# A change to a kernel

A Trainium2 kernel in raw Bass. Each change is traced through the code before it is run; then its result is given, and at the end why.

## The inputs

From the reference program:

~~~python
kernel_name = 'mk_sandwich_d1_jaxref_r2_b403cd'
_drawn_inputs = setup_inputs
def setup_inputs(seed: int=0):
    np.random.seed(seed)
    _w = jnp.asarray
    def _L0_attn_setup():
        import jax, jax.numpy as jnp
        import numpy as np
        H = 16
        W = 64
        NEG = -1000000000.0
        def _neighborhood(t, nb):
            tp = jnp.pad(t, ((0, 0), (W, W), (0, 0), (0, 0)))
            idx = jnp.arange(nb)[:, None] * W + jnp.arange(3 * W)[None, :]
            return tp[:, idx]
        key = jax.random.key(seed)
        k0, k1, k2 = jax.random.split(key, 3)
        B, N, C = (2, 2048, 512)
        x = jax.random.normal(k0, (B, N, C), dtype=jnp.float32)
        w_qkv = jax.random.normal(k1, (C, 3 * C), dtype=jnp.float32) * 0.02
        w_out = jax.random.normal(k2, (C, C), dtype=jnp.float32) * 0.02
        b_out = jnp.zeros((C,), dtype=jnp.float32)
        return {'x': x, 'w_qkv': w_qkv, 'w_out': w_out, 'b_out': b_out}
    _L0_attn_in = _L0_attn_setup()
    def _L0_ffn_setup():
        import jax, jax.numpy as jnp
        import numpy as np
        B, N, D = (4, 1024, 512)
        SPARSITY = 0.01
        key = jax.random.key(seed)
        k1, k2, k3 = jax.random.split(key, 3)
        x = jax.random.normal(k1, (B, N, D), dtype=jnp.float32)
        spatial = jax.random.normal(k2, (D, D), dtype=jnp.float32) * 0.02
        freq = jnp.fft.fft(spatial, axis=-1)
        k = int(D * SPARSITY)
        mag = jnp.abs(freq)
        kth = jax.lax.top_k(mag, k)[0][:, -1:]
        w_sparse = jnp.where(mag >= kth, freq, 0.0 + 0j)
        bias = jax.random.normal(k3, (D,), dtype=jnp.float32) * 0.01
        return {'x': x, 'w_freq_real': jnp.real(w_sparse).astype(jnp.float32), 'w_freq_imag': jnp.imag(w_sparse).astype(jnp.float32), 'bias': bias}
    _L0_ffn_in = _L0_ffn_setup()
    _d = {'L0_attn_x': _L0_attn_in['x'], 'L0_attn_w_qkv': _L0_attn_in['w_qkv'], 'L0_attn_w_out': _L0_attn_in['w_out'], 'L0_attn_b_out': _L0_attn_in['b_out'], 'L0_ffn_w_freq_real': _L0_ffn_in['w_freq_real'], 'L0_ffn_w_freq_imag': _L0_ffn_in['w_freq_imag'], 'L0_ffn_bias': _L0_ffn_in['bias']}
    _x0 = _d['L0_attn_x']
    _d['L0_attn_x'] = jax.random.normal(jax.random.fold_in(jax.random.key(seed), 1), (2, 8192, 512), dtype=_x0.dtype)
    del _x0
    return _d
def setup_inputs(seed=0):
    import zlib
    import numpy as np
    out = dict(_drawn_inputs(seed))
    spreads = {'L0_attn_b_out': (0.0, 0.1)}
    factors = {'L0_ffn_bias': 8.0}
    for name, (base, spread) in spreads.items():
        noise = np.random.default_rng([zlib.crc32(name.encode()), seed]).standard_normal(out[name].shape)
        drawn = base * np.exp(spread * noise) if base else spread * noise
        out[name] = jnp.asarray(drawn.astype(out[name].dtype))
    for name, factor in factors.items():
        out[name] = (out[name] * factor).astype(out[name].dtype)
    return out
~~~

## The kernel

This version passes the check below. Parts that the changes do not touch are left out, as marked.

~~~python
import numpy as np
import concourse.bass as bass
from concourse import mybir
from contextlib import ExitStack
F32 = mybir.dt.float32
F32R = mybir.dt.float32r
BF16 = mybir.dt.bfloat16
ACT = mybir.ActivationFunctionType
ALU = mybir.AluOpType
AX = mybir.AxisListType
P = 128
BATCH, SEQ, D = 2, 8192, 512
HEADS, WIN = 16, 64
DH = D // HEADS
SCALE = float(DH) ** -0.5
HALF = WIN // 2
TOK = BATCH * SEQ
KT = D // P
CHUNK = 512
NCHUNK = TOK // CHUNK
CPB = SEQ // CHUNK
TILES = CHUNK // P
SPAN = CHUNK + 2 * HALF
PSEQ = SEQ + 2 * HALF
NGLOB = SEQ // WIN
GROUPS = HEADS // 4
# ... lines 27 to 35 stand in the diff
    def banned(key, query):
        ok = (key - query >= 0) & (key - query <= WIN - 1)
        return np.where(ok, 0.0, NEG).astype(np.float32)
    part = np.arange(P)[:, None]
    return banned(np.arange(P + WIN)[None, :], part)
# ... lines 41 to 64 stand in the diff
        ve = [sb(f"ve{u}", [P, TILES], F32) for u in range(2)]
        rstd = [sb(f"rstd{u}", [P, TILES], F32) for u in range(2)]
        mhalf = sb("mhalf_a", [P, TILES], F32)
        pt = [ctx.enter_context(nc.psum_tensor(f"pt{i}", [P, KT, P], F32)) for i in range(2)]
        po = [ctx.enter_context(nc.psum_tensor(f"po{i}", [P, D], F32)) for i in range(6)]
# ... lines 70 to 78 left out
        bn_done, aggr_done = sem("bn_done"), sem("aggr_done")
        ve_done, rstd_done = sem("ve_done"), sem("rstd_done")
# ... lines 81 to 88 stand in the diff
                eng.wait_ge(s, c * per + off)
        def chunks(eng, body, first):
            first()
            for c in range(2):
                body(c, c, 2)
            with eng.Fori(1, NCHUNK // 2 - 1) as pair:
                for u in range(2):
                    body(pair * 2 + u, u, 2)
            body(NCHUNK - 2, 0, 1)
            body(NCHUNK - 1, 1, 0)
        with nc.Block() as block:
            @block.sync
            def _(sp):
# ... lines 102 to 127 left out
                def body(c, u, follow):
# ... lines 129 to 134 left out
                    for src, qd, kd in ((o_hi[u], q_hi_d, k_hi_d), (o_lo[u], q_lo_d, k_lo_d)):
                        sp.dma_start(qd.rearrange("(a p) n -> p a n", p=P)[:, :, bass.ds(c * CHUNK, CHUNK)],
                                     src[:, 0:KT, :].bitcast(F32)).then_inc(stored[u], 16)
                        sp.dma_start(kd.rearrange("(a p) n -> p a n", p=P)[:, :, bass.ds(pad_at, CHUNK)],
                                     src[:, KT:NOUT, :].bitcast(F32)).then_inc(stored[u], 16)
                    sp.dma_start(v_d[bass.ds(pad_at, CHUNK), :].rearrange("(t p) d -> p t d", p=P),
                                 o_v[u][:]).then_inc(stored[u], 16)
# ... lines 142 to 162 stand in the diff
                pool.memset(negs[:], NEG).then_inc(inited, 1)
                pool.memset(mhalf[:], -0.5).then_inc(inited, 1)
                pool.wait_ge(inited, 3)
                def rstds(c, u):
                    pool.wait_ge(aggr_done, c * TILES + TILES)
                    pool.sem_inc(held, 1)
                    pool.tensor_scalar(ve[u][:], mv[u][:, :, 1], EPS, None, ALU.add).then_inc(ve_done, 1)
                    pool.wait_ge(ve_done, c + 1)
                    pool.tensor_tensor(rstd[u][:], ve[u][:], mhalf[:], ALU.pow).then_inc(rstd_done, 1)
                def body(c, u, follow):
                    pool.wait_ge(ev_act, c * (NOUT + TILES) + NOUT)
                    pool.wait_ge(ev_dve, c * NOUT + NOUT)
                    for src, dst in ((o_hi[u], kg_hi), (o_lo[u], kg_lo)):
                        pool.tensor_copy(dst[:, :, bass.ds(c * (CHUNK // WIN), CHUNK // WIN)],
# ... lines 177 to 183 stand in the diff
                    part, kt = n // KT, n % KT
                    act.wait_ge(raw_loaded[n % TILES], 16 * (n // TILES + 1))
                    nc.scalar.activation(w_hi[:, kt, part * D:(part + 1) * D], w_raw[:, n % TILES, :], ACT.Copy).then_inc(w_hi_done, 1)
# ... lines 187 to 203 left out
                def first():
                    for n in range(KT):
                        piece(n)
                    for t in range(TILES):
                        t_evac(0, 0, t)
# ... lines 209 to 214 stand in the diff
                    part, kt = n // KT, n % KT
                    dve.wait_ge(w_hi_done, n + 1)
                    nc.vector.tensor_tensor(w_lo[:, kt, part * D:(part + 1) * D], w_raw[:, n % TILES, :],
                                            w_hi[:, kt, part * D:(part + 1) * D].bitcast(F32), ALU.subtract).then_inc(w_lo_done, 1)
# ... lines 219 to 239 left out
                def first():
                    for t in range(TILES):
                        stats(0, 0, t)
                    for t in range(TILES):
                        norm(0, 0, t)
                    for n in range(KT):
                        piece(n)
                    for t in range(TILES):
                        t_evac(0, 0, t)
                    for n in range(KT, 2 * KT):
                        piece(n)
                    for t in range(TILES):
                        stats(1, 1, t)
                def body(c, u, follow):
# ... lines 254 to 259 left out
                    for o in range(NOUT + TILES):
                        if follow and o % 3 == 2:
                            t_evac(c + 1, 1 - u, o // 3)
                        if o < NOUT:
                            dve.wait_ge(ev_act, c * (NOUT + TILES) + o + 1)
                            nc.vector.tensor_tensor(o_lo[u][:, o, :], po[o % 6][:], o_hi[u][:, o, :].bitcast(F32),
                                                    ALU.subtract).then_inc(ev_dve, 1)
                        if isinstance(c, int) and c == 0 and o < KT:
                            piece(2 * KT + o)
# ... lines 269 to 274 stand in the diff
                def transposes(c, u, t):
                    pe.wait_ge(xn_done, c * TILES + t + 1)
                    at_least(pe, t_lo, TILES, c, t - 1)
                    for k in range(KT):
                        last = nc.tensor.transpose(pt[t % 2][:, k, :], xb[u][:, t, k * P:(k + 1) * P], ident[:])
                    last.then_inc(t_done, 1)
                def body(c, u, follow):
                    pe.wait_ge(t_hi, c * TILES + TILES)
                    pe.wait_ge(t_lo, c * TILES + TILES)
                    for o in range(NOUT + TILES):
# ... lines 285 to 292 left out
                        for k in range(KT):
                            for n, (ha, wa) in enumerate(((ht_hi, w_hi), (ht_lo, w_hi), (ht_hi, w_lo))):
# ... lines 295 to 298 left out
                                else:
                                    t = o - NOUT
                                    last = nc.tensor.matmul(po[o % 6][:], ha[u][:, k, t * P:(t + 1) * P],
# ... lines 302 to 305 left out
                def first():
# ... lines 307 to 331 stand in the diff
        for r, (qd, kd, gd) in enumerate(((q_hi_d, k_hi_d, kg_hi_d), (q_hi_d, k_lo_d, kg_lo_d), (q_lo_d, k_hi_d, kg_hi_d))):
            dst = slice(r * DH, (r + 1) * DH)
            sp.dma_start(qs[dst, :, :].bitcast(F32),
                         qd[rows, :].rearrange("(h p) n -> p h n", p=DH)[:, :, c * CHUNK:(c + 1) * CHUNK]).then_inc(done, 16)
            sp.dma_start(ks[dst, :, 0:SPAN].bitcast(F32),
                         kd[rows, :].rearrange("(h p) n -> p h n", p=DH)[:, :, pad_at:pad_at + SPAN]).then_inc(done, 16)
            sp.dma_start(ks[dst, :, SPAN:KROW].bitcast(F32),
# ... lines 339 to 467 stand in the diff
        rs = [sb(f"rsb{s}", [P, TILES], F32) for s in range(3)]
        nm = [sb(f"nmb{s}", [P, TILES], F32) for s in range(3)]
        ps_max = pb("ps_max", [P, 3, 512])
        ps_sc = [pb(f"ps_sc{b}", [P, 512]) for b in range(2)]
# ... lines 472 to 475 left out
        m_loaded = [sem(f"m_loaded{g}") for g in range(GROUPS)]
# ... lines 477 to 479 left out
        sc_scored, sc_exped = sem("sc_scored"), sem("sc_exped")
# ... lines 481 to 496 left out
        def at_least(eng, s, n):
            if n > 0:
                eng.wait_ge(s, n)
# ... lines 500 to 529 left out
        UNITS = [(*it, hp) for it in ORDER if it[0] in ("loc", "glob", "last", "mt", "tr") for hp in range(1 + (it[0] == "loc"))]
# ... lines 531 to 537 left out
        with nc.Block() as block:
            @block.sync
            def _(sp):
                def load_values(c, g):
                    pad_at = c * CHUNK + (c // CPB) * (PSEQ - SEQ)
                    cols = slice(g * P, (g + 1) * P)
                    sp.dma_start(vw[g][:], v_d[pad_at:pad_at + CHUNK, cols].rearrange("(t p) d -> p t d", p=P)).then_inc(v_loaded[g], 16)
# ... lines 545 to 552 stand in the diff
                        row = s * CHUNK + i * P
                        sp.dma_start(xb[:, i, :], x.rearrange("b n d -> (b n) d")[row:row + P, :]).then_inc(x_loaded[i], 16)
                    if name == "pvgo" and s + GROUPS < STEPS:
                        sp.wait_ge(pvgo_done, s + 1)
                        load_values(s // GROUPS + 1, s % GROUPS)
                    if name == "glob" and i == 3 and s + GROUPS < STEPS:
                        sp.wait_ge(sc_scored, unit(s, "glob", 3) + 1)
                        stacks.load(sp, s // GROUPS + 1, s % GROUPS)
                    if name == "za":
                        sp.wait_ge(z_done, s * TILES + i + 1)
                        sp.dma_start(out.rearrange("b n d -> (b n) d")[s * CHUNK + i * P:s * CHUNK + (i + 1) * P, :],
                                     yb[:, i, :]).then_inc(y_stored[i], 16)
                for it in ORDER:
                    item(*it)
                for i in range(TILES):
# ... lines 568 to 573 stand in the diff
                    pool.tensor_scalar(ve[k][:, i:i + 1], mv[k][:, i, 1:2], EPS, None, ALU.add).then_inc(ve_done[k], 1)
                    pool.wait_ge(ve_done[k], n)
                    pool.tensor_tensor(rs[k][:, i:i + 1], ve[k][:, i:i + 1], mhalf[:], ALU.pow).then_inc(rs_done[k], 1)
# ... lines 577 to 579 left out
                def item(name, s, i):
# ... lines 581 to 610 left out
                    if name == "za":
                        pool.wait_ge(ln_done[2], n)
                        pool.tensor_tensor(yb[:, i, :], yb[:, i, :], xb[:, i, :], ALU.add).then_inc(z_done, 1)
                for it in ORDER:
                    item(*it)
# ... lines 616 to 621 stand in the diff
                def item(name, s, i):
                    if name == "loc":
                        at_least(act, pvl_done, 5 * (s - 1) + i + 1)
# ... lines 625 to 637 left out
                    if name == "glob":
# ... lines 639 to 641 left out
                        nc.scalar.activation(p_glob[:, i, :], ps_sc[n % 2][:], ACT.Exp, scale=SCALE).then_inc(sc_exped, 1)
                    if name == "mt":
                        n = unit(s, "mt", 0)
# ... lines 645 to 656 stand in the diff
                        nc.scalar.activation(o_loc[s % 2][:], ps_o[:], ACT.Copy).then_inc(o_copied, 1)
# ... lines 658 to 670 left out
                    if name == "z":
                        norm(2, s, i, yb[:, i, :], yb[:, i, :])
                for it in ORDER:
# ... lines 674 to 680 stand in the diff
                    dve.wait_ge(bn_done[k], n)
                    nc.vector.bn_aggr(mv[k][:, i, :], bn[k][:, i, :]).then_inc(aggr_done[k], 1)
                def item(name, s, i):
                    if name == "maxr":
                        u = 8 * s + i
                        tile, pair = i // 2, i % 2
                        low, high = max_banks(u)[2:]
                        if i == 0 and s > 1:
                            dve.wait_ge(sc_scored, unit(s - 2, "mt", 0) + 1)
# ... lines 690 to 697 stand in the diff
                        nc.vector.transpose(s_t[:], ps_s[:]).then_inc(sums_step, 1)
# ... lines 699 to 714 left out
                    if name == "otl":
                        dve.wait_ge(oth_done, s + 1)
                        nc.vector.tensor_tensor(ot_lo[:, s % GROUPS, :], o_loc[s % 2][:], ot_hi[:, s % GROUPS, :].bitcast(F32),
                                                ALU.subtract).then_inc(otl_done, 1)
# ... lines 719 to 724 stand in the diff
                        dve.wait_ge(y_added, n)
                        stats(0, s, i, yb[:, i, :])
# ... lines 727 to 738 left out
                    if name == "ffns":
                        dve.wait_ge(z_added, n)
                        stats(2, s, i, yb[:, i, :])
                for it in ORDER:
# ... lines 743 to 749 stand in the diff
                def both_keys(g, h, i):
                    at = h * KROW + i * P
                    local = ks_flat[g][0:ROWS_MAX, at:at + MW]
# ... lines 753 to 764 left out
                def item(name, s, i):
                    g = s % GROUPS
                    if name == "max":
# ... lines 768 to 777 left out
                        for b in (first, second):
                            last = nc.tensor.matmul(ps_max[:, b, 0:MW], ident_b[:], mask[:], start=False, stop=True, skip_group_check=True)
                        last.then_inc(max_scored, 1)
                    if name == "mt":
# ... lines 782 to 794 stand in the diff
                            n = unit(s, "loc", i, hp)
                            bank_free(n)
                            for h in range(2):
                                last = nc.tensor.matmul(ps_sc[n % 2][:, (h + 1) * MW - w:(h + 1) * MW],
# ... lines 799 to 870 left out
def build(nc, x, w_qkv, w_out, b_out, w_real, w_imag, b_ffn, dft_d, mask_d, ident_d, out):
    dram = lambda n, shape: nc.dram_tensor(n, shape, F32, kind="Internal").ap()
    q_hi_d, q_lo_d = dram("q_hi_d", (D, TOK)), dram("q_lo_d", (D, TOK))
    k_hi_d, k_lo_d = dram("k_hi_d", (D, BATCH * PSEQ)), dram("k_lo_d", (D, BATCH * PSEQ))
    v_d = dram("v_d", (BATCH * PSEQ, D))
# ... lines 876 to 896 stand in the diff
    from concourse.bass_utils import run_bass_kernel_spmd as run
# ... lines 898 to 908 left out
~~~

## The check

Each version is built for the chip and then run in the instruction-level simulator with its race detector on. The run must end, and the outputs must be finite and agree with the reference within bounds. A version can fail by a data race, a semaphore race, a deadlock, NaN or inf, wrong values, a read of memory that it has not written, or a refusal by the build. The simulator fills memory that was never written with NaN and refuses most reads of bytes that still belong to an earlier tile.

## Change 1, to the kernel above

~~~diff
--- before.py
+++ after.py
@@ -27,9 +27,10 @@
 ROWS_MAX = 3 * DH + 1
 ROWS_EXP = 3 * DH + 3
 KROW = SPAN + NGLOB
+EVEN, ODD = D // 2 + 1, D // 2 - 1
 PADS = 9 * BATCH
-CONST_MADE = 5 + 3 * GROUPS
-CONST_LOADS = 16 * (2 + 2 * GROUPS)
+CONST_MADE = 5
+EARLY = 2
 NEG = -1e30
 EPS = 1e-5
 def masks():
@@ -41,24 +42,26 @@
 def dft():
     n = np.arange(D)
     angle = 2.0 * np.pi * ((n[:, None] * n[None, :]) % D) / D
-    c, s = np.cos(angle), np.sin(angle)
-    return np.stack([c, s, c / D, -s / D]).astype(np.float32)
-def project_phase(nc, x, w_qkv, q_hi_d, q_lo_d, k_hi_d, k_lo_d, v_d, kg_hi_d, kg_lo_d, bias_d, ident_d,
-                  xb, v0, qk0, ident, w_real, w_imag, dft_d, spec_loaded, stores):
+    return np.stack([np.cos(angle), np.sin(angle)]).astype(np.float32)
+def project_phase(nc, x, w_qkv, q_hi_d, q_lo_d, k_hi_d, k_lo_d, v_d, kg_hi_d, kg_lo_d, bias_d, ident_d, mask_d,
+                  w_real, w_imag, dft_d, w_out, common, stacks):
     NOUT = 2 * KT
     PIECES = 3 * KT
     with ExitStack() as ctx:
         sb = lambda n, s, d: ctx.enter_context(nc.sbuf_tensor(n, s, d))
         sem = lambda n: ctx.enter_context(nc.semaphore(n))
+        xb, v0, qk0, ident, w_hi, w_lo = common.xb, common.v0, common.qk0, common.ident, common.w_hi, common.w_lo
+        ht_hi, ht_lo = common.ht_hi, common.ht_lo
         o_hi = [qk0, sb("o_hi1", [P, NOUT, CHUNK], F32R)]
-        o_lo = [sb(f"o_lo{u}", [P, NOUT, CHUNK], F32R) for u in range(2)]
+        o_lo = [common.o_lo0, sb("o_lo1", [P, NOUT, CHUNK], F32R)]
         o_v = [v0, sb("o_v1", [P, TILES, D], F32)]
         kg_hi = sb("kg_hi", [P, KT, BATCH * NGLOB], F32R)
         kg_lo = sb("kg_lo", [P, KT, BATCH * NGLOB], F32R)
-        ht_hi = [sb(f"ht_hi{u}", [P, KT, CHUNK], F32R) for u in range(2)]
-        ht_lo = [sb(f"ht_lo{u}", [P, KT, CHUNK], F32R) for u in range(2)]
-        w_hi = sb("w_hi", [P, KT, 3 * D], F32R)
-        w_lo = sb("w_lo", [P, KT, 3 * D], F32R)
+        at, bt = sb("at", [P, KT, D], F32), sb("bt", [P, KT, D], F32)
+        wr, wi = xb
+        cos, sin, wo = v0[:, :, 0:EVEN], qk0[:, 0:KT, 0:ODD].bitcast(F32), qk0[:, KT:2 * KT, :].bitcast(F32)
+        odd = v0[:, :, EVEN:EVEN + ODD], qk0[:, 0:KT, ODD:2 * ODD].bitcast(F32)
+        m_hi, m_lo, wo_hi, wo_lo = ht_hi[1], ht_lo[1], ht_hi[0], ht_lo[0]
         w_raw = o_v[1]
         bn = [sb(f"bn{u}", [P, TILES, 6], F32) for u in range(2)]
         mv = [sb(f"mv{u}", [P, TILES, 2], F32) for u in range(2)]
@@ -81,8 +84,13 @@
         xn_done = sem("xn_done")
         t_done, t_hi, t_lo = sem("t_done"), sem("t_hi"), sem("t_lo")
         mm_done, ev_act, ev_dve = sem("mm_done"), sem("ev_act"), sem("ev_dve")
-        stored, kg_stored, pads = stores
-        kg_copied = sem("kg_copied")
+        stored = [sem(f"stored{u}") for u in range(2)]
+        kg_copied, kg_stored, pads = sem("kg_copied"), sem("kg_stored"), sem("pads")
+        spec_loaded = [sem(f"spec_loaded{k}") for k in range(2)]
+        spec_mm, odd_copied, spec_sum = sem("spec_mm"), sem("odd_copied"), sem("spec_sum")
+        m_scaled, row_made = sem("m_scaled"), sem("row_made")
+        m_sum, split_hi, split_lo = sem("m_sum"), sem("split_hi"), sem("split_lo")
+        banks = [*(p[:].rearrange("p a n -> p (a n)") for p in pt), *(p[:] for p in po)]
         x_v = x.rearrange("b (n p) d -> p (b n) d", p=P)
         def at_least(eng, s, per, c, off):
             if not isinstance(c, int) or per * c + off > 0:
@@ -142,21 +150,29 @@
                 def load_spectral():
                     rows = lambda src: src.rearrange("(a p) n -> p a n", p=P)
                     sp.wait_ge(t_done, NCHUNK * TILES)
-                    sp.dma_start(xb[0][:], rows(w_real)).then_inc(spec_loaded, 16)
-                    sp.dma_start(xb[1][:], rows(w_imag)).then_inc(spec_loaded, 16)
+                    sp.dma_start(wr[:], rows(w_real)).then_inc(spec_loaded[0], 16)
+                    sp.dma_start(wi[:], rows(w_imag)).then_inc(spec_loaded[0], 16)
                     sp.wait_ge(stored[0], 16 * 5 * NCHUNK // 2)
                     sp.wait_ge(kg_copied, 2 * NCHUNK - 2)
-                    sp.dma_start(v0[:], rows(dft_d[0])).then_inc(spec_loaded, 16)
-                    for k in range(2):
-                        sp.dma_start(qk0[:, k * KT:(k + 1) * KT, :].bitcast(F32), rows(dft_d[1 + k])).then_inc(spec_loaded, 16)
+                    sp.dma_start(cos, rows(dft_d[0])[:, :, 0:EVEN]).then_inc(spec_loaded[0], 16)
+                    sp.dma_start(sin, rows(dft_d[1])[:, :, 1:ODD + 1]).then_inc(spec_loaded[0], 16)
+                    sp.dma_start(wo, rows(w_out)).then_inc(spec_loaded[1], 16)
+                    sp.wait_ge(kg_copied, 2 * NCHUNK)
+                    sp.dma_start(kg_hi_d.rearrange("(a p) n -> p a n", p=P), kg_hi[:].bitcast(F32)).then_inc(kg_stored, 16)
+                    sp.dma_start(kg_lo_d.rearrange("(a p) n -> p a n", p=P), kg_lo[:].bitcast(F32)).then_inc(kg_stored, 16)
                 def body_or_last(c, u, follow):
                     if follow == 0:
                         load_spectral()
                     body(c, u, follow)
                 chunks(sp, body_or_last, lambda: None)
-                sp.wait_ge(kg_copied, 2 * NCHUNK)
-                sp.dma_start(kg_hi_d.rearrange("(a p) n -> p a n", p=P), kg_hi[:].bitcast(F32)).then_inc(kg_stored, 16)
-                sp.dma_start(kg_lo_d.rearrange("(a p) n -> p a n", p=P), kg_lo[:].bitcast(F32)).then_inc(kg_stored, 16)
+                sp.wait_ge(kg_stored, 32)
+                sp.wait_ge(pads, 16 * PADS)
+                for g in range(EARLY):
+                    sp.wait_ge(stacks.q_made, g + 1)
+                    sp.wait_ge(stacks.k_made[g], 2)
+                    stacks.load(sp, 0, g)
+                for u in range(2):
+                    sp.wait_ge(stored[u], 16 * 5 * NCHUNK // 2)
             @block.gpsimd
             def _(pool):
                 pool.memset(zero[:], 0.0).then_inc(inited, 1)
@@ -177,7 +193,17 @@
                                          src[:, KT:NOUT, ::WIN].bitcast(F32)).then_inc(kg_copied, 1)
                     if follow == 2:
                         rstds(c + 2, u)
-                chunks(pool, body, lambda: [rstds(u, u) for u in range(2)])
+                def first():
+                    pool.dma_start(stacks.mask[:], mask_d).then_inc(stacks.mask_cast, 16)
+                    pool.dma_start(stacks.ident_b[:], ident_d).then_inc(stacks.ident_cast, 16)
+                    for u in range(2):
+                        rstds(u, u)
+                    for a, half in ((0, slice(0, DH // 2)), (1, slice(DH // 2, DH))):
+                        pool.memset(stacks.ones[:, a, half], 1.0).then_inc(stacks.const_made, 1)
+                        pool.memset(stacks.ones[:, 1 - a, half], 0.0).then_inc(stacks.const_made, 1)
+                    pool.memset(stacks.mhalf[:], -0.5).then_inc(stacks.const_made, 1)
+                    pool.memset(stacks.one_row[:], 1.0).then_inc(row_made, 1)
+                chunks(pool, body, first)
             @block.scalar
             def _(act):
                 def piece(n):
@@ -209,6 +235,23 @@
                     for n in range(KT, 2 * KT):
                         piece(n)
                 chunks(act, body, first)
+                act.wait_ge(spec_loaded[1], 16)
+                for k in range(KT):
+                    nc.scalar.activation(wo_hi[:, k, :], wo[:, k, :], ACT.Copy).then_inc(split_hi, 1)
+                act.wait_ge(row_made, 1)
+                for g in range(EARLY):
+                    act.wait_ge(stacks.k_made[g], 2)
+                    stacks.load_ones(act, g)
+                for n in range(2 * KT):
+                    act.wait_ge(spec_mm, n + 1)
+                    nc.scalar.activation(odd[n % 2][:, n // 2, :], banks[(2 * n + 1) % 8][:, 0:ODD], ACT.Copy).then_inc(odd_copied, 1)
+                for a in range(KT):
+                    act.wait_ge(spec_mm, 2 * KT + a + 1)
+                    nc.scalar.activation(odd[0][:, a, :], banks[2 * a + 1][:, 0:ODD], ACT.Copy).then_inc(odd_copied, 1)
+                    act.wait_ge(m_sum, 3 * a + 3)
+                    nc.scalar.activation(wr[:, a, :], wi[:, a, :], ACT.Copy, scale=1.0 / D).then_inc(m_scaled, 1)
+                    act.wait_ge(m_scaled, a + 1)
+                    nc.scalar.activation(m_hi[:, a, :], wr[:, a, :], ACT.Copy).then_inc(split_hi, 1)
             @block.vector
             def _(dve):
                 def piece(n):
@@ -269,6 +312,35 @@
                         if follow == 2 and o >= NOUT:
                             stats(c + 2, u, o - NOUT)
                 chunks(dve, body, first)
+                def mirrored(dst, even, odd, sign, done):
+                    plus, minus = (ALU.add, ALU.subtract) if sign > 0 else (ALU.subtract, ALU.add)
+                    half = D // 2
+                    nc.vector.tensor_tensor(dst[:, 1:half], even[:, 1:half], odd, plus).then_inc(done, 1)
+                    nc.vector.tensor_tensor(dst[:, half + 1:D], even[:, half - 1:0:-1], odd[:, ::-1], minus).then_inc(done, 1)
+                    nc.vector.tensor_copy(dst[:, 0:half + 1:half], even[:, 0:half + 1:half]).then_inc(done, 1)
+                stacks.set_queries(nc, 0)
+                stacks.set_keys(nc.vector, 0)
+                for a in range(KT):
+                    for n, dst in ((2 * a, at), (2 * a + 1, bt)):
+                        dve.wait_ge(odd_copied, n + 1)
+                        mirrored(dst[:, a, :], banks[2 * n % 8], odd[n % 2][:, a, :], 1 if dst is at else -1, spec_sum)
+                    if a == 0:
+                        stacks.set_queries(nc, 1)
+                        stacks.set_keys(nc.vector, 1)
+                    if a in (1, 2):
+                        stacks.set_queries(nc, a + 1)
+                for k in range(KT):
+                    dve.wait_ge(split_hi, k + 1)
+                    nc.vector.tensor_tensor(wo_lo[:, k, :], wo[:, k, :], wo_hi[:, k, :].bitcast(F32), ALU.subtract).then_inc(split_lo, 1)
+                def low(a):
+                    dve.wait_ge(split_hi, KT + a + 1)
+                    nc.vector.tensor_tensor(m_lo[:, a, :], wr[:, a, :], m_hi[:, a, :].bitcast(F32), ALU.subtract).then_inc(split_lo, 1)
+                for a in range(KT):
+                    dve.wait_ge(odd_copied, 2 * KT + a + 1)
+                    mirrored(wi[:, a, :], banks[2 * a], odd[0][:, a, :], -1, m_sum)
+                    if a > 0:
+                        low(a - 1)
+                low(KT - 1)
             @block.tensor
             def _(pe):
                 pe.wait_ge(ident_loaded, 16)
@@ -307,25 +379,81 @@
                     for t in range(TILES):
                         transposes(0, 0, t)
                 chunks(pe, body, first)
+                def product(bank, left, right, a):
+                    width = EVEN if right is cos else ODD
+                    for k in range(KT):
+                        last = nc.tensor.matmul(bank[:, 0:width], left[:, k, a * P:(a + 1) * P], right[:, k, :], start=k == 0, stop=k == KT - 1)
+                    return last
+                pe.wait_ge(spec_loaded[0], 16 * 4)
+                pe.wait_ge(t_lo, NCHUNK * TILES)
+                pe.wait_ge(ev_dve, NCHUNK * NOUT)
+                for n in range(2 * KT):
+                    a = n // 2
+                    if n == 2:
+                        pe.wait_ge(ev_act, NCHUNK * (NOUT + TILES))
+                    at_least(pe, spec_sum, 3, n, -9)
+                    even, odds = ((wr, wi), (wi, wr))[n % 2]
+                    product(banks[2 * n % 8], even, cos, a)
+                    product(banks[(2 * n + 1) % 8], odds, sin, a).then_inc(spec_mm, 1)
+                pe.wait_ge(spec_sum, 6 * KT)
+                for a in range(KT):
+                    product(banks[2 * a], at, cos, a)
+                    product(banks[2 * a + 1], bt, sin, a).then_inc(spec_mm, 1)
+class Common:
+    def __init__(self, nc, ctx):
+        sb = lambda n, s, d: ctx.enter_context(nc.sbuf_tensor(n, s, d))
+        self.xb = [sb(f"xb{u}", [P, TILES, D], F32) for u in range(2)]
+        self.v0 = sb("v0", [P, TILES, D], F32)
+        self.qk0 = sb("qk0", [P, 2 * KT, CHUNK], F32R)
+        self.ident = sb("ident", [P, P], F32)
+        self.ht_hi = [sb(f"ht_hi{u}", [P, KT, CHUNK], F32R) for u in range(2)]
+        self.ht_lo = [sb(f"ht_lo{u}", [P, KT, CHUNK], F32R) for u in range(2)]
+        self.w_both = sb("w_both", [P, 2 * KT * 3 * D], F32R)
+        half = KT * 3 * D
+        self.w_hi, self.w_lo = (self.w_both[:, i * half:(i + 1) * half].rearrange("p (k n) -> p k n", k=KT) for i in range(2))
+        self.low = sb("o_lo0", [P, 2 * KT * CHUNK], F32R)
+        self.o_lo0 = self.low[:].rearrange("p (k n) -> p k n", k=2 * KT)
 class Stacks:
-    def __init__(self, nc, ctx, ident, dram):
+    def __init__(self, nc, ctx, common, dram):
         sb = lambda n, s, d: ctx.enter_context(nc.sbuf_tensor(n, s, d))
         sem = lambda n: ctx.enter_context(nc.semaphore(n))
         self.dram = dram
-        self.qs = [sb(f"qs{g}", [P, 4, CHUNK], F32R) for g in range(GROUPS)]
-        self.ks_flat = [sb(f"ks{g}", [P, 4 * KROW + WIN], F32R) for g in range(GROUPS)]
-        self.ks = [k[:, 0:4 * KROW].rearrange("p (h n) -> p h n", h=4) for k in self.ks_flat]
+        q_size, k_size = 4 * CHUNK, 4 * KROW + WIN
+        wide, low = common.w_both, common.low
+        self.qs = [wide[:, g * q_size:(g + 1) * q_size].rearrange("p (h n) -> p h n", h=4) for g in range(GROUPS)]
+        at = GROUPS * q_size
+        self.ks_flat = [wide[:, at:at + k_size], low[:, 0:k_size]]
+        self.th = wide[:, at + k_size:at + k_size + 2 * D].rearrange("p (u k n) -> p u k n", u=2, k=KT)
+        self.tl = low[:, k_size:k_size + 2 * D].rearrange("p (u k n) -> p u k n", u=2, k=KT)
         self.ones = sb("ones", [P, 2, DH], F32)
         self.mask = sb("mask", [P, P + WIN], BF16)
-        self.ident, self.ident_b = ident, sb("ident_b", [P, P], BF16)
-        self.bo, self.bf = sb("bo", [P, D], F32), sb("bf", [P, D], F32)
+        self.ident, self.ident_b = common.ident, sb("ident_b", [P, P], BF16)
         self.mhalf = sb("mhalf_b", [P, 1], F32)
-        self.const_made, self.const_loaded = sem("const_made"), sem("const_loaded")
+        self.one_row = sb("one_row", [1, SPAN], F32)
+        self.const_made, self.ones_loaded = sem("const_made"), [sem(f"ones_loaded{g}") for g in range(GROUPS)]
+        self.q_made, self.k_made = sem("q_made"), [sem(f"k_made{g}") for g in range(GROUPS)]
         self.mask_cast, self.ident_cast = sem("mask_cast"), sem("ident_cast")
         self.st_loaded = [sem(f"st_loaded{g}") for g in range(GROUPS)]
+    def rest(self, nc, ctx):
+        k_size = 4 * KROW + WIN
+        self.ks_flat += [ctx.enter_context(nc.sbuf_tensor(f"ks{g}", [P, k_size], F32R))[:] for g in range(EARLY, GROUPS)]
+    def keys(self, g):
+        return self.ks_flat[g][:, 0:4 * KROW].rearrange("p (h n) -> p h n", h=4)
+    def set_queries(self, nc, g):
+        nc.vector.memset(self.qs[g][3 * DH:ROWS_EXP, :, :].bitcast(F32), 1.0).then_inc(self.q_made, 1)
+    def set_keys(self, eng, g):
+        eng.memset(self.ks_flat[g][3 * DH:ROWS_EXP, 0:4 * KROW].bitcast(F32), 0.0).then_inc(self.k_made[g], 1)
+        eng.wait_ge(self.k_made[g], 1)
+        eng.memset(self.ks_flat[g][0:ROWS_MAX, 4 * KROW:4 * KROW + WIN].bitcast(F32), 0.0).then_inc(self.k_made[g], 1)
+    def load_ones(self, act, g):
+        ks, row = self.keys(g), self.one_row
+        act.dma_start(ks[ROWS_MAX:ROWS_MAX + 1, :, 0:SPAN].bitcast(F32),
+                      row[:].rearrange("o (a n) -> o a n", a=1).to_broadcast([1, 4, SPAN])).then_inc(self.ones_loaded[g], 16)
+        act.dma_start(ks[ROWS_MAX + 1:ROWS_EXP, :, SPAN:KROW].bitcast(F32),
+                      row[:, 0:4 * NGLOB].rearrange("o (h n) -> o h n", h=4)).then_inc(self.ones_loaded[g], 16)
     def load(self, sp, c, g):
         q_hi_d, q_lo_d, k_hi_d, k_lo_d, kg_hi_d, kg_lo_d, bias_d = self.dram
-        qs, ks, done = self.qs[g], self.ks[g], self.st_loaded[g]
+        qs, ks, done = self.qs[g], self.keys(g), self.st_loaded[g]
         pad_at = c * CHUNK + (c // CPB) * (PSEQ - SEQ)
         glob_at = (c // CPB) * NGLOB
         rows = slice(g * P, (g + 1) * P)
@@ -339,129 +467,35 @@
                          gd[rows, :].rearrange("(h p) n -> p h n", p=DH)[:, :, glob_at:glob_at + NGLOB]).then_inc(done, 16)
         sp.dma_start(ks[3 * DH:ROWS_MAX, :, 0:SPAN].bitcast(F32),
                      bias_d[:, pad_at:pad_at + SPAN].rearrange("o (a n) -> o a n", a=1).to_broadcast([1, 4, SPAN])).then_inc(done, 16)
-def spectral_phase(nc, dft_d, w_out, b_out, b_ffn, ident_d, mask_d, m_hi, m_lo, wo_hi, wo_lo,
-                   xb, v0, qk0, spec_loaded, stores, stacks):
-    with ExitStack() as ctx:
-        sb = lambda n, s, d: ctx.enter_context(nc.sbuf_tensor(n, s, d))
-        sem = lambda n: ctx.enter_context(nc.semaphore(n))
-        wr, wi = xb
-        tr = [v0[:], qk0[:, 0:KT, :].bitcast(F32), qk0[:, KT:2 * KT, :].bitcast(F32), sb("dft3", [P, KT, D], F32)[:]]
-        wo = sb("wo_raw", [P, KT, D], F32)
-        nwr = sb("nwr", [P, KT, D], F32)
-        at, bt = sb("at", [P, KT, D], F32), sb("bt", [P, KT, D], F32)
-        one_row = sb("one_row", [1, SPAN], F32)
-        ps = [ctx.enter_context(nc.psum_tensor(f"pm{i}", [P, D], F32)) for i in range(4)]
-        loaded, neg_done, mm_done, ab_done = sem("s_loaded"), sem("s_neg"), sem("s_mm"), sem("s_ab")
-        hi_done, lo_done, row_made = sem("s_hi"), sem("s_lo"), sem("s_row")
-        stored, kg_stored, pads = stores
-        qs, ks, ks_flat = stacks.qs, stacks.ks, stacks.ks_flat
-        def wait_stores(eng):
-            eng.wait_ge(kg_stored, 32)
-            for u in range(2):
-                eng.wait_ge(stored[u], 16 * 5 * NCHUNK // 2)
-        with nc.Block() as block:
-            @block.sync
-            def _(sp):
-                rows = lambda src: src.rearrange("(a p) n -> p a n", p=P)
-                for src, dst in ((dft_d[3], tr[3]), (w_out, wo[:])):
-                    sp.dma_start(dst, rows(src)).then_inc(loaded, 16)
-                for src, dst in ((b_out, stacks.bo), (b_ffn, stacks.bf)):
-                    sp.dma_start(dst[:], src.rearrange("(o n) -> o n", o=1).to_broadcast([P, D])).then_inc(stacks.const_loaded, 16)
-                wait_stores(sp)
-                sp.wait_ge(pads, 16 * PADS)
-                sp.wait_ge(stacks.const_made, CONST_MADE)
-                for g in range(GROUPS):
-                    stacks.load(sp, 0, g)
-            @block.gpsimd
-            def _(pool):
-                pool.dma_start(stacks.mask[:], mask_d).then_inc(stacks.mask_cast, 16)
-                pool.dma_start(stacks.ident_b[:], ident_d).then_inc(stacks.ident_cast, 16)
-                pool.memset(one_row[:], 1.0).then_inc(row_made, 1)
-                for a, half in ((0, slice(0, DH // 2)), (1, slice(DH // 2, DH))):
-                    pool.memset(stacks.ones[:, a, half], 1.0).then_inc(stacks.const_made, 1)
-                    pool.memset(stacks.ones[:, 1 - a, half], 0.0).then_inc(stacks.const_made, 1)
-                pool.memset(stacks.mhalf[:], -0.5).then_inc(stacks.const_made, 1)
-            @block.tensor
-            def _(pe):
-                pe.wait_ge(spec_loaded, 16 * 5)
-                steps = [(wr, tr[0], wi, tr[1]), (wi, tr[0], nwr, tr[1]), (at, tr[2], bt, tr[3])]
-                n = 0
-                for l0, r0, l1, r1 in steps:
-                    if l1 is nwr:
-                        pe.wait_ge(neg_done, 1)
-                    if l0 is at:
-                        pe.wait_ge(loaded, 16 * 2)
-                        pe.wait_ge(ab_done, 2 * KT)
-                    for a in range(KT):
-                        if 4 <= n < 2 * KT:
-                            pe.wait_ge(ab_done, n - 3)
-                        for k in range(KT):
-                            nc.tensor.matmul(ps[n % 4][:], l0[:, k, a * P:(a + 1) * P], r0[:, k, :], start=k == 0, stop=False)
-                            last = nc.tensor.matmul(ps[n % 4][:], l1[:, k, a * P:(a + 1) * P], r1[:, k, :], start=False, stop=k == KT - 1)
-                        last.then_inc(mm_done, 1)
-                        n += 1
-            @block.scalar
-            def _(act):
-                act.wait_ge(loaded, 16 * 2)
-                wait_stores(act)
-                for k in range(KT):
-                    nc.scalar.activation(wo_hi[:, k, :], wo[:, k, :], ACT.Copy).then_inc(hi_done, 1)
-                act.wait_ge(row_made, 1)
-                act.wait_ge(stacks.const_made, CONST_MADE)
-                for g in range(GROUPS):
-                    act.dma_start(ks[g][ROWS_MAX:ROWS_MAX + 1, :, 0:SPAN].bitcast(F32),
-                                  one_row[:].rearrange("o (a n) -> o a n", a=1).to_broadcast([1, 4, SPAN])).then_inc(stacks.const_loaded, 16)
-                    act.dma_start(ks[g][ROWS_MAX + 1:ROWS_EXP, :, SPAN:KROW].bitcast(F32),
-                                  one_row[:, 0:4 * NGLOB].rearrange("o (h n) -> o h n", h=4)).then_inc(stacks.const_loaded, 16)
-                for a in range(KT):
-                    act.wait_ge(mm_done, 2 * KT + a + 1)
-                    nc.scalar.activation(m_hi[:, a, :], ps[a][:], ACT.Copy).then_inc(hi_done, 1)
-            @block.vector
-            def _(dve):
-                dve.wait_ge(spec_loaded, 16 * 5)
-                nc.vector.tensor_scalar(nwr[:], wr[:], -1.0, None, ALU.mult).then_inc(neg_done, 1)
-                for g in range(GROUPS):
-                    nc.vector.memset(ks_flat[g][3 * DH:ROWS_EXP, 0:4 * KROW].bitcast(F32), 0.0).then_inc(stacks.const_made, 1)
-                    nc.vector.memset(ks_flat[g][0:ROWS_MAX, 4 * KROW:4 * KROW + WIN].bitcast(F32), 0.0).then_inc(stacks.const_made, 1)
-                for n in range(2 * KT):
-                    dve.wait_ge(mm_done, n + 1)
-                    nc.vector.tensor_copy((at if n < KT else bt)[:, n % KT, :], ps[n % 4][:]).then_inc(ab_done, 1)
-                    if n == 3:
-                        wait_stores(dve)
-                        for g in range(GROUPS):
-                            nc.vector.memset(qs[g][3 * DH:ROWS_EXP, :, :].bitcast(F32), 1.0).then_inc(stacks.const_made, 1)
-                for k in range(KT):
-                    dve.wait_ge(hi_done, k + 1)
-                    nc.vector.tensor_tensor(wo_lo[:, k, :], wo[:, k, :], wo_hi[:, k, :].bitcast(F32), ALU.subtract).then_inc(lo_done, 1)
-                for a in range(KT):
-                    dve.wait_ge(hi_done, KT + a + 1)
-                    nc.vector.tensor_tensor(m_lo[:, a, :], ps[a][:], m_hi[:, a, :].bitcast(F32), ALU.subtract).then_inc(lo_done, 1)
-def attention_phase(nc, x, v_d, m_hi, m_lo, wo_hi, wo_lo, xb, yb, p_glob, qk0, stacks, out):
+def attention_phase(nc, x, v_d, b_out, b_ffn, common, stacks, out):
     with ExitStack() as ctx:
         sb = lambda n, s, d: ctx.enter_context(nc.sbuf_tensor(n, s, d))
         pb = lambda n, s: ctx.enter_context(nc.psum_tensor(n, s, F32))
         sem = lambda n: ctx.enter_context(nc.semaphore(n))
         MW = P + WIN
         HALF_Q = DH // 2
-        qs, ks, ks_flat, st_loaded = stacks.qs, stacks.ks, stacks.ks_flat, stacks.st_loaded
-        ones, mask, ident, ident_b, bo, bf, mhalf = (stacks.ones, stacks.mask, stacks.ident, stacks.ident_b,
-                                                     stacks.bo, stacks.bf, stacks.mhalf)
+        xb, yb, p_glob, qk0, th, tl = *common.xb, common.v0, common.qk0, stacks.th, stacks.tl
+        m_hi, m_lo, wo_hi, wo_lo = common.ht_hi[1], common.ht_lo[1], common.ht_hi[0], common.ht_lo[0]
+        stacks.rest(nc, ctx)
+        bo, bf = sb("bo", [P, D], F32), sb("bf", [P, D], F32)
+        bias_loaded = sem("bias_loaded")
+        qs, ks_flat, st_loaded = stacks.qs, stacks.ks_flat, stacks.st_loaded
+        ks = [stacks.keys(g) for g in range(GROUPS)]
+        ones, mask, ident, ident_b, mhalf = stacks.ones, stacks.mask, stacks.ident, stacks.ident_b, stacks.mhalf
         p_loc = qk0[:].rearrange("p a n -> p (a n)")[:, 0:16 * MW].bitcast(F32).rearrange("p (i h n) -> p i h n", i=4, h=4)
         vw = [sb(f"vw{g}", [P, 4, P], F32) for g in range(GROUPS)]
         vl = [sb(f"vl{g}", [WIN, P], F32) for g in range(GROUPS)]
         vg = [sb(f"vg{g}", [P, P], F32) for g in range(GROUPS)]
         p_last = sb("p_last", [WIN, 4, WIN], F32)
-        mx = [sb(f"mx{u}", [P, TILES, 2, 4], F32) for u in range(2)]
-        mt = sb("mt", [8, CHUNK], F32R)
-        s_t = sb("s_t", [P, CHUNK], F32)
+        mx = [sb(f"mx{u}", [P, 2, 4, TILES], F32) for u in range(2)]
+        mt = sb("mt", [8 * TILES, P], F32R)
         s_inv = sb("s_inv", [P, 2, CHUNK // DH], F32)
         r_loc, r_glob = sb("r_loc", [P, CHUNK], F32), sb("r_glob", [P, CHUNK], F32)
+        s_t = r_glob
         o_loc = [sb(f"o_loc{u}", [P, CHUNK], F32) for u in range(2)]
         o_glob = sb("o_glob", [P, CHUNK], F32)
         ot_hi = sb("ot_hi", [P, KT, CHUNK], F32R)
         ot_lo = sb("ot_lo", [P, KT, CHUNK], F32R)
-        th = sb("th", [P, 2, KT, P], F32R)
-        tl = sb("tl", [P, 2, KT, P], F32R)
         bn = [sb(f"bnb{s}", [P, TILES, 6], F32) for s in range(3)]
         mv = [sb(f"mvb{s}", [P, TILES, 2], F32) for s in range(3)]
         ve = [sb(f"veb{s}", [P, TILES], F32) for s in range(3)]
@@ -545,8 +579,14 @@
                     sp.dma_start(vl[g][:], v_d[pad_at + CHUNK:pad_at + CHUNK + WIN, cols]).then_inc(v_loaded[g], 16)
                     at = (c // CPB) * PSEQ + HALF
                     sp.dma_start(vg[g][:], v_d[at:at + SEQ, cols].rearrange("(t w) d -> t w d", w=WIN)[:, 0, :]).then_inc(v_loaded[g], 16)
-                for g in range(GROUPS):
-                    load_values(0, g)
+                load_values(0, 0)
+                for g in range(EARLY, GROUPS):
+                    sp.wait_ge(stacks.k_made[g], 2)
+                    stacks.load(sp, 0, g)
+                    load_values(0, g - 1)
+                load_values(0, GROUPS - 1)
+                for src, dst in ((b_out, bo), (b_ffn, bf)):
+                    sp.dma_start(dst[:], src.rearrange("(o n) -> o n", o=1).to_broadcast([P, D])).then_inc(bias_loaded, 16)
                 def item(name, s, i):
                     if name == "x":
                         at_least(sp, z_done, (s - 1) * TILES + i + 1)
@@ -568,6 +608,9 @@
                     sp.wait_ge(y_stored[i], 16 * NCHUNK)
             @block.gpsimd
             def _(pool):
+                for g in range(EARLY, GROUPS):
+                    stacks.set_keys(pool, g)
+                    pool.wait_ge(stacks.k_made[g], 2)
                 def rstd(k, c, i):
                     n = c * TILES + i + 1
                     pool.wait_ge(aggr_done[k], n)
@@ -616,6 +659,9 @@
             @block.scalar
             def _(act):
                 nc.scalar.preload_act_table_set("natural_log_exp_and_others")
+                for g in range(EARLY, GROUPS):
+                    act.wait_ge(stacks.k_made[g], 2)
+                    stacks.load_ones(act, g)
                 def norm(k, c, i, dst, src):
                     act.wait_ge(nm_done[k], c * TILES + i + 1)
                     nc.scalar.activation(dst, src, ACT.Identity, scale=rs[k][:, i:i + 1], bias=nm[k][:, i:i + 1]).then_inc(ln_done[k], 1)
@@ -645,12 +691,12 @@
                         act.wait_ge(sc_scored, n + 1)
                         if s > 0:
                             act.wait_ge(m_loaded[(s - 1) % GROUPS], 32 * ((s - 1) // GROUPS + 1))
-                        nc.scalar.activation(mt[:], ps_sc[n % 2][0:8, :], ACT.Copy, scale=-1.0).then_inc(sc_exped, 1)
+                        nc.scalar.activation(mt[:], ps_sc[n % 2][0:8 * TILES, 0:P], ACT.Copy, scale=-1.0).then_inc(sc_exped, 1)
                         act.wait_ge(sc_exped, n + 1)
                         q = qs[s % GROUPS]
                         for r in range(2):
-                            act.dma_start(q[ROWS_MAX + r:ROWS_MAX + r + 1, :, :].bitcast(F32),
-                                          mt[4 * r:4 * r + 4, :].bitcast(F32)).then_inc(m_loaded[s % GROUPS], 16)
+                            act.dma_start(q[ROWS_MAX + r:ROWS_MAX + r + 1, :, :].bitcast(F32).rearrange("o h (t n) -> o (h t) n", t=TILES),
+                                          mt[4 * TILES * r:4 * TILES * (r + 1), :].bitcast(F32)).then_inc(m_loaded[s % GROUPS], 16)
                     if name == "oc":
                         act.wait_ge(pvl_done, 5 * s + 5)
                         at_least(act, otl_done, s - 1)
@@ -674,7 +720,6 @@
                     item(*it)
             @block.vector
             def _(dve):
-                dve.wait_ge(stacks.const_loaded, CONST_LOADS)
                 def stats(k, c, i, src):
                     n = c * TILES + i + 1
                     nc.vector.bn_stats(bn[k][:, i, :], src).then_inc(bn_done[k], 1)
@@ -690,8 +735,8 @@
                         dve.wait_ge(max_scored, u + 1)
                         near = high - low == 1
                         for b, h, n in ((low, 2 * pair, 2),) if near else ((low, 2 * pair, 1), (high, 2 * pair + 1, 1)):
-                            nc.vector.tensor_reduce(mx[s % 2][:, tile, 1, h:h + n], ps_max[:, b:b + n, MW:MW + NGLOB], axis=AX.X, op=ALU.max)
-                            last = nc.vector.tensor_reduce(mx[s % 2][:, tile, 0, h:h + n], ps_max[:, b:b + n, 0:MW], axis=AX.X, op=ALU.max)
+                            nc.vector.tensor_reduce(mx[s % 2][:, 1, h:h + n, tile], ps_max[:, b:b + n, MW:MW + NGLOB], axis=AX.X, op=ALU.max)
+                            last = nc.vector.tensor_reduce(mx[s % 2][:, 0, h:h + n, tile], ps_max[:, b:b + n, 0:MW], axis=AX.X, op=ALU.max)
                         last.then_inc(max_taken, 1)
                     if name == "sums":
                         dve.wait_ge(pvgs_done, s + 1)
@@ -719,6 +764,8 @@
                     n = s * TILES + i + 1
                     if name == "outa":
                         dve.wait_ge(out_mm, n)
+                        if n == 1:
+                            dve.wait_ge(bias_loaded, 32)
                         at_least(dve, y_stored[i], s * 16)
                         nc.vector.tensor_tensor(yb[:, i, :], ps_misc[:], bo[:], ALU.add).then_inc(y_added, 1)
                     if name == "outs":
@@ -743,7 +790,6 @@
                     item(*it)
             @block.tensor
             def _(pe):
-                pe.wait_ge(stacks.const_loaded, CONST_LOADS)
                 pe.wait_ge(stacks.mask_cast, 16)
                 pe.wait_ge(stacks.ident_cast, 16)
                 pe.wait_ge(stacks.const_made, CONST_MADE)
@@ -782,13 +828,13 @@
                         n = unit(s, "mt", 0)
                         bank_free(n)
                         pe.wait_ge(max_taken, 8 * s + 8)
-                        for t in range(TILES):
-                            last = nc.tensor.transpose(ps_sc[n % 2][0:8, t * P:(t + 1) * P],
-                                                       mx[s % 2][:, t, :, :].rearrange("p a h -> p (a h)"), ident[:])
-                        last.then_inc(sc_scored, 1)
+                        nc.tensor.transpose(ps_sc[n % 2][0:8 * TILES, 0:P], mx[s % 2][:].rearrange("p a h t -> p (a h t)"),
+                                            ident[:]).then_inc(sc_scored, 1)
                     if name == "loc":
                         if i == 0:
                             pe.wait_ge(m_loaded[g], 32 * (s // GROUPS + 1))
+                            if s < GROUPS:
+                                pe.wait_ge(stacks.ones_loaded[g], 32)
                         x0 = max(0, P * i - WIN)
                         w = P * (i + 1) - x0
                         for hp in range(2):
@@ -876,21 +922,11 @@
     kg_hi_d, kg_lo_d = dram("kg_hi_d", (D, BATCH * NGLOB)), dram("kg_lo_d", (D, BATCH * NGLOB))
     bias_d = dram("bias_d", (1, BATCH * PSEQ))
     with ExitStack() as ctx:
-        sb = lambda n, s, d: ctx.enter_context(nc.sbuf_tensor(n, s, d))
-        sem = lambda n: ctx.enter_context(nc.semaphore(n))
-        xb = [sb(f"xb{u}", [P, TILES, D], F32) for u in range(2)]
-        v0 = sb("v0", [P, TILES, D], F32)
-        qk0 = sb("qk0", [P, 2 * KT, CHUNK], F32R)
-        ident = sb("ident", [P, P], F32)
-        spec_loaded = sem("spec_loaded")
-        stores = [sem(f"stored{u}") for u in range(2)], sem("kg_stored"), sem("pads")
-        project_phase(nc, x, w_qkv, q_hi_d, q_lo_d, k_hi_d, k_lo_d, v_d, kg_hi_d, kg_lo_d, bias_d, ident_d,
-                      xb, v0, qk0, ident, w_real, w_imag, dft_d, spec_loaded, stores)
-        m_hi, m_lo, wo_hi, wo_lo = (sb(n, [P, KT, D], F32R) for n in ("m_hi", "m_lo", "wo_hi", "wo_lo"))
-        stacks = Stacks(nc, ctx, ident, (q_hi_d, q_lo_d, k_hi_d, k_lo_d, kg_hi_d, kg_lo_d, bias_d))
-        spectral_phase(nc, dft_d, w_out, b_out, b_ffn, ident_d, mask_d, m_hi, m_lo, wo_hi, wo_lo,
-                       xb, v0, qk0, spec_loaded, stores, stacks)
-        attention_phase(nc, x, v_d, m_hi, m_lo, wo_hi, wo_lo, xb[0], xb[1], v0, qk0, stacks, out)
+        common = Common(nc, ctx)
+        stacks = Stacks(nc, ctx, common, (q_hi_d, q_lo_d, k_hi_d, k_lo_d, kg_hi_d, kg_lo_d, bias_d))
+        project_phase(nc, x, w_qkv, q_hi_d, q_lo_d, k_hi_d, k_lo_d, v_d, kg_hi_d, kg_lo_d, bias_d, ident_d, mask_d,
+                      w_real, w_imag, dft_d, w_out, common, stacks)
+        attention_phase(nc, x, v_d, b_out, b_ffn, common, stacks, out)
 _INS = ['L0_attn_x', 'L0_attn_w_qkv', 'L0_attn_w_out', 'L0_attn_b_out', 'L0_ffn_w_freq_real', 'L0_ffn_w_freq_imag', 'L0_ffn_bias']
 def kernel(**inputs):
     import concourse.bacc as bacc
~~~

### Trace

**1. Hunks in order.**
- Constants: `EVEN` = 257, `ODD` = 255, `CONST_MADE` = 5, `EARLY` = 2. `dft()` keeps two matrices.
- Project phase: `w_hi`/`w_lo` are views of `w_both`, and `o_lo[0]` is a view of `common.low`. `at` and `bt` are new. `wr`/`wi` use `xb`, and `cos`, `sin`, `odd`, `wo` use `v0`/`qk0`. New semaphores and `banks` cover the 8 PSUM banks.
- SP: spectral loads, the `kg` stores, then stack loads for g = 0, 1. Pool: mask casts, `ones`, `one_row`.
- ACT, DVE and PE gain a spectral tail after `chunks`. DVE's tail writes `stacks.qs[0..3]` and `ks_flat[0..1]`.
- `Common` and `Stacks` lay `qs`, `ks_flat[0]`, `th` over `w_both`, and `ks_flat[1]`, `tl` over `low`. The spectral phase is removed.
- Attention: late keys, bias loads, the `mx`/`mt` layout, `s_t = r_glob`, one transpose for `mt`, and `ones_loaded` waits.

**2. View sizes.** `KROW` = 576 + 128 = 704, so `k_size` = 2816 + 64 = 2880. `w_both` holds 2·4·1536 = 12288 elements. `qs` takes 0..8191, `ks_flat[0]` takes 8192..11071 and `th` takes 11072..12095. `low` holds 4096 elements: keys 0..2879, `tl` 2880..3903. All views fit.

**3. Space.**
- Common in bytes: 16384 + 8192 + 16384 + 512 + 32768 + 49152 + 16384 = 139776. The stacks add 256 + 384 + 256 + 4 + 2304 = 3204, giving 142980.
- The project phase adds 16384·2 + 8192 + 8192 + 16384 = 65536, plus about 336 of small tiles: 208852.
- Attention adds 23040 + 4096 + 8192 + 2048 + 2048 + 1024 + 256 + 512 + 128 + 4096 + 4096 + 2048 + 16384 = 67968, plus about 528: 211476.
- The Trainium skill's SBUF page leaves about 208 KiB = 212992 bytes usable. Both printed sums are below it. Padding and the left-out tiles (`zero`, `negs`) are not printed, so some risk remains.

**4. Spectral loads.** `wr`/`wi` overwrite `xb` after `t_done` reaches 32·4, when all transposes have read it. `cos`, `sin`, `wo` wait for `stored[0]` = 16·5·16 and `kg_copied` = 62, which covers all of chunks 0..30 for u = 0. `v0` columns split 257 + 255 = 512. PE waits `spec_loaded[0]` = 64, all four loads. `wo` has its own semaphore. Closed.

**5. PSUM in PE's tail.** n = 0 uses banks 0, 1 (`pt`), after `t_lo` = 128. n = 1 uses banks 2, 3 = `po[0]`, `po[1]`, last used by o = 6, 7, covered by `ev_dve` = 256. n = 2 uses `po[2]`, `po[3]`, used by V outputs o = 8, 9, so `ev_act` = 32·12 = 384 is awaited. n = 4 returns to banks 0, 1 with `spec_sum` ≥ 3, which is one `mirrored`; that call waited `odd_copied` ≥ 1. n = 7 asks for 12, i.e. four calls, covering n = 3. The last group waits 24. DVE reads even-numbered banks and ACT odd-numbered ones. Closed.

**6. Spectral algebra.** `at` = wr·cos + wi·sin: columns 1..255 add and mirrored columns subtract. `bt` takes wi·cos − wr·sin with sign −1. The product at·cos − bt·sin, scaled 1/D, matches the removed `c / D`, `-s / D`. Columns 0 and 256 are copied from the cosine part, where the sine is zero. Closed.

**7. DVE's first writes after `chunks`.** The order is `chunks(dve, body, first)`, then `stacks.set_queries(nc, 0)` and `stacks.set_keys(nc.vector, 0)`. The first is `memset(self.qs[g][3 * DH:ROWS_EXP, :, :]...)`: partitions 96..98, `w_both` elements 0..2047. These are `w_hi` bytes: all of k = 0 (0..1535) and columns 0..511 of k = 1. Is every matmul reading `w_hi` finished?

DVE's last trip is `body(NCHUNK - 1, 1, 0)`, c = 31 and follow = 0. `if follow and ...` and `if follow == 2 ...` are false. Only o = 0..7 run anything, with `dve.wait_ge(ev_act, c * (NOUT + TILES) + o + 1)`. The final wait is `ev_act` ≥ 372 + 8 = 380. For o = 8..11 the printed branches do nothing.

**8. PE at that time.** PE's body runs o = 0..11. At o ≥ 8 it issues the V products, `matmul(po[o % 6][:], ha[u][:, k, t * P:(t + 1) * P], ...`, over `w_hi` and `w_lo`. The rest of the operand is left out, but `piece(n)` with `PIECES` = 3·KT fills three parts, and Q and K take o = 0..7; part 2, columns 1024..1535, is V's. At k = 0 those are elements 1024..1535, inside `qs[0]`. The contraction covers 128 partitions, 96..98 included.

`ev_act` = 380 proves only o = 0..7 finished on PE; o = 8..11 would be proved by 384. Could a bank dependency push PE past them? o = 8 reuses `po[2]`, o = 11 reuses `po[5]`, each freed by earlier evacuations; that orders DVE's reads before PE's writes, not PE's later weight reads before DVE's memset. Each V output needs 4·3 matmuls of 512 columns, so PE is likely still in o = 8..11 when DVE reaches the memset.

**9. Other possible order for that memset.** `set_queries` contains no wait. DVE's lines 254 to 259 precede the loop, so a wait there cannot cover o = 11 of chunk 31 without stopping DVE's own o = 0..7, whose subtraction PE's last banks need. The engines run independently per the Trainium skill's overview page. The write-after-read pair is unordered.

`set_keys(…, 0)` has the same defect: elements 8192..11007 are `w_lo` offsets 2048..4863, holding V's columns of k = 1 (2560..3071) and k = 2 (4096..4607), partitions 96..98. Its `k_made` wait orders only its own first memset.

**10. Are the other early writes covered?** `set_queries(nc, 1)` and `set_keys(…, 1)` follow `mirrored` at a = 0, which needs `odd_copied` ≥ 2, hence `spec_mm` ≥ 2, after every projection matmul in PE order. `low` was released by `stored[0]` and `kg_copied` through `spec_loaded[0]`. Queries 2 and 3 are later still. ACT's tail follows its own V evacuations, so `wo_hi` in `ht_hi[0]` is safe. Only the g = 0 pair lacks this chain.

**11. Attention, briefly.** `mx` is flattened as (a h t) = 32 columns, so one transpose gives 32 rows. `mt` rows 16r..16r+15 go to row 97 + r as (h t), matching. `ones_loaded[g]` = 32 matches two DMAs. `bo` is read after `bias_loaded` = 32. For `s_t = r_glob`, the deciding lines 699 to 714 are left out.

**12. Weighing.** The first fault met is the unordered DVE memset of `qs[0]` over `w_hi` while PE may still read it for V outputs of chunk 31. No printed wait orders the two on any schedule. Corrupted V rows could follow, but the race detector should report the overlap first. Space is a smaller risk. The forecast is a data race.

Verdict before the run: it fails with a data race (chance of passing: 8 in 100).

### Result

The version failed with a data race.

~~~text
RaceCondition: Single-core race (core 0)
WRITE(w_both) without proper synchronization with prior op READ(w_both) which is PE instruction #5086, but this WRITE is only synchronized with PE instructions through #5072.
Prior Instruction I-2443 :  PE Matmult out=[dt.float32@po3_set:[[512, 128], [1, 512]]] in=[dt.float32r@w_both_set+1024:[[12288, 128], [1, 512]], dt.float32r@ht_lo1_set+128:[[2048, 128], [1, 128]]] start_tensor_calc=False stop_tensor_calc=False tile_size=(128, 128) tile_position=(0, 0) 
Current Instruction I-1227 : DVE Memset out=[dt.float32@w_both_set+1179648:[[12288, 3], [1, 2048]]] mode=Const constant=1065353216  update:S[q_made]++1
~~~

## Trying a fix

Step 7: the DVE memset into `w_both` carries `q_made`, so it is `set_queries(nc, 0)`; PE is covered through #5072, not #5086, a V product. DVE must wait for `ev_act` = 384. Separately, ACT waits for `k_made[1]` before the `odd_copied` increments that DVE needs to set it.

~~~diff
--- before.py
+++ after.py
@@ -239,11 +239,11 @@
                 for k in range(KT):
                     nc.scalar.activation(wo_hi[:, k, :], wo[:, k, :], ACT.Copy).then_inc(split_hi, 1)
+                for n in range(2 * KT):
+                    act.wait_ge(spec_mm, n + 1)
+                    nc.scalar.activation(odd[n % 2][:, n // 2, :], banks[(2 * n + 1) % 8][:, 0:ODD], ACT.Copy).then_inc(odd_copied, 1)
                 act.wait_ge(row_made, 1)
                 for g in range(EARLY):
                     act.wait_ge(stacks.k_made[g], 2)
                     stacks.load_ones(act, g)
-                for n in range(2 * KT):
-                    act.wait_ge(spec_mm, n + 1)
-                    nc.scalar.activation(odd[n % 2][:, n // 2, :], banks[(2 * n + 1) % 8][:, 0:ODD], ACT.Copy).then_inc(odd_copied, 1)
                 for a in range(KT):
                     act.wait_ge(spec_mm, 2 * KT + a + 1)
@@ -319,4 +319,5 @@
                     nc.vector.tensor_tensor(dst[:, half + 1:D], even[:, half - 1:0:-1], odd[:, ::-1], minus).then_inc(done, 1)
                     nc.vector.tensor_copy(dst[:, 0:half + 1:half], even[:, 0:half + 1:half]).then_inc(done, 1)
+                dve.wait_ge(ev_act, NCHUNK * (NOUT + TILES))
                 stacks.set_queries(nc, 0)
                 stacks.set_keys(nc.vector, 0)
~~~

`ev_act` = 32·12 = 384 follows every V output, so it covers both g = 0 memset pairs. ACT needs nothing from DVE's tail to reach it. With the ones loads moved, ACT first supplies `odd_copied` 1 and 2, after which DVE sets `k_made[1]`, so that cycle is gone. No count or allocation changes. The remaining risk is a fault in the attention phase, such as `s_t = r_glob`, whose lines are partly left out. Chance of passing: 66 in 100.

The patched version passed the check.

The run confirms that both hunks together pass the check; neither was tested alone, and the patched version was not run on a chip. The patch cures the race and removes the circular wait. It gives up overlap of the g = 0 memsets with the last V evacuations, and of `load_ones` for g = 0 with the odd copies. "both g = 0 memset pairs" miscounts: there are three memsets, one for queries and two for keys.

## Why change 1 failed

Bytes of a buffer laid over weights may be written only after the last matmul that reads those bytes, and DVE's own outputs stop four short of that. `ev_act` counts ACT's V evacuations too, each of which follows its matmuls. Before the change, the stacks were separate tensors, filled in the spectral phase's own later block.

The second rule is that an engine must not wait for work whose producer still needs that engine's later increments. Before the change, ACT waited there for `const_made` from memsets that needed nothing ACT issued afterwards.

A chip could be harmed by the race: the skill's overview page says that engines run in parallel unless a semaphore orders them, so 1.0 may replace V weights before PE reads them. Whether it does depends on timing (not run).

The trace in hindsight. The forecast was right. Steps 7 and 8 decided it: 380 against 384, with V's columns 1024..1535 inside `qs[0]`. The message settles step 8's left-out operand.

Step 5's bank ordering is right, but its "Closed" is false for progress: the `odd_copied` chain that it relies on never starts. The code shows a certain deadlock behind the race (no run showed it), because ACT's `for g in range(EARLY)` comes before its first odd copy. Step 10 passes over it too. The patched version runs that loop after the first eight odd copies, which removes it.

Step 12's "Space is a smaller risk" is settled: the build succeeded. Steps 3, 8, 9 and 11 met left-out lines.

To carry over. When a buffer is overlaid on weights, compare what the writing engine has waited for with the last matmul that reads the bytes it will write, counting outputs evacuated by another engine. Where work moves into one block, also follow each new wait to its increment and check that the incrementing engine does not need the waiter first.
